# Edge-MLP stage: PSUM banks reassigned between feature transposes and row results, with the PE and DVE loops unrolled by 24

A Trainium2 kernel in raw Bass, reviewed for correctness before it was run.

## The reference

~~~python
import numpy as np
import jax
import jax.numpy as jnp
def _softmax(x, axis=-1):
    return jax.nn.softmax(x, axis=axis)
def _gelu(x):
    return jax.nn.gelu(x, approximate=True)
def _silu(x):
    return jax.nn.silu(x)
def _sigmoid(x):
    return jax.nn.sigmoid(x)
def _layernorm(x, axis=-1, eps=1e-05):
    m = jnp.mean(x, axis=axis, keepdims=True)
    v = jnp.var(x, axis=axis, keepdims=True)
    return (x - m) / jnp.sqrt(v + eps)
def _scatter_add(tgt, idx, src, axis=0):
    return tgt.at[idx].add(src)
def _segment_sum(src, seg, n):
    return jax.ops.segment_sum(src, seg, n)
kernel_name = 'mk_gnn_preln_d2_gnn_r32_00f11a'
def setup_inputs(seed: int=0):
    np.random.seed(seed)
    _w = jnp.asarray
    def _rec_inputs():
        import jax
        import jax.numpy as jnp
        _gk = jax.random.key(seed)
        x = -8.776e-05 + 1 * jax.random.normal(jax.random.fold_in(_gk, 1), (3125, 256), jnp.float32)
        _s = jax.random.randint(jax.random.fold_in(_gk, 2), (25000,), 0, 3125, jnp.int32)
        _d = jax.random.randint(jax.random.fold_in(_gk, 3), (25000,), 0, 3125, jnp.int32)
        _loop = jnp.arange(3125, dtype=jnp.int32)
        src = jnp.concatenate([_s, _d, _loop])
        dst = jnp.concatenate([_d, _s, _loop])
        _o = jnp.argsort(dst, stable=True)
        src = src[_o]
        dst = dst[_o]
        edge_attr_64 = jax.random.uniform(jax.random.fold_in(_gk, 12), (53125, 64), jnp.float32, 0.0, 1)
        edge_weight = jax.random.uniform(jax.random.fold_in(_gk, 14), (53125,), jnp.float32, 0.0, 0.999995)
        return (x, src, dst, edge_attr_64, edge_weight)
    x, src, dst, edge_attr_64, edge_weight = _rec_inputs()
    def _L0_gnn_setup():
        import jax, jax.numpy as jnp
        import numpy as np
        N = 625
        E = 7500
        H = 256
        NH = 8
        HD = H // NH
        NRBF = 64
        EPS = 1e-05
        key = jax.random.key(seed)
        ks = jax.random.split(key, 20)
        s = 0.05
        return {'x': jax.random.normal(ks[0], (N, H), jnp.float32), 'edge_index': jax.random.randint(ks[1], (2, E), 0, N, dtype=jnp.int64), 'rbf': jax.random.uniform(ks[2], (E, NRBF), jnp.float32), 'cutoff': jax.random.uniform(ks[3], (E,), jnp.float32), 'w1': jax.random.normal(ks[4], (NRBF, H), jnp.float32) * s, 'b1': jnp.zeros((H,), jnp.float32), 'w2': jax.random.normal(ks[5], (H, H), jnp.float32) * s, 'b2': jnp.zeros((H,), jnp.float32), 'ln_w': jnp.ones((H,), jnp.float32), 'ln_b': jnp.zeros((H,), jnp.float32), 'wq': jax.random.normal(ks[6], (H, H), jnp.float32) * s, 'bq': jnp.zeros((H,), jnp.float32), 'wk': jax.random.normal(ks[7], (H, H), jnp.float32) * s, 'bk': jnp.zeros((H,), jnp.float32), 'wv': jax.random.normal(ks[8], (H, H), jnp.float32) * s, 'bv': jnp.zeros((H,), jnp.float32), 'wo': jax.random.normal(ks[9], (H, H), jnp.float32) * s, 'bo': jnp.zeros((H,), jnp.float32), 'gate': jnp.array([0.1], jnp.float32)}
    _L0_gnn_all = _L0_gnn_setup()
    _L0_gnn_in = {k: v for k, v in _L0_gnn_all.items() if k in ('w1', 'b1', 'w2', 'b2', 'ln_w', 'ln_b', 'wq', 'bq', 'wk', 'bk', 'wv', 'bv', 'wo', 'bo', 'gate')}
    del _L0_gnn_all
    def _L1_gnn_setup():
        import jax, jax.numpy as jnp
        import numpy as np
        N_NODES = 3125
        N_EDGES = 50000
        IN_FEATS = 256
        OUT_FEATS = 64
        NHEAD = 4
        ALPHA = 0.2
        key = jax.random.key(seed)
        k1, k2, k3, k4, k5, k6 = jax.random.split(key, 6)
        stdv_w = np.sqrt(6.0 / (IN_FEATS + OUT_FEATS * NHEAD))
        stdv_a = np.sqrt(6.0 / (NHEAD + OUT_FEATS))
        return {'x': jax.random.normal(k1, (N_NODES, IN_FEATS), dtype=jnp.float32), 'W': jax.random.uniform(k2, (IN_FEATS, OUT_FEATS * NHEAD), minval=-stdv_w, maxval=stdv_w, dtype=jnp.float32), 'a_l': jax.random.uniform(k3, (1, NHEAD, OUT_FEATS), minval=-stdv_a, maxval=stdv_a, dtype=jnp.float32), 'a_r': jax.random.uniform(k4, (1, NHEAD, OUT_FEATS), minval=-stdv_a, maxval=stdv_a, dtype=jnp.float32), 'row': jax.random.randint(k5, (N_EDGES,), 0, N_NODES, dtype=jnp.int32), 'col': jax.random.randint(k6, (N_EDGES,), 0, N_NODES, dtype=jnp.int32)}
    _L1_gnn_all = _L1_gnn_setup()
    _L1_gnn_in = {k: v for k, v in _L1_gnn_all.items() if k in ('W', 'a_l', 'a_r')}
    del _L1_gnn_all
    return {'x': x, 'src': src, 'dst': dst, 'edge_attr_64': edge_attr_64, 'edge_weight': edge_weight, 'L0_gnn_w1': _L0_gnn_in['w1'], 'L0_gnn_b1': _L0_gnn_in['b1'], 'L0_gnn_w2': _L0_gnn_in['w2'], 'L0_gnn_b2': _L0_gnn_in['b2'], 'L0_gnn_ln_w': _L0_gnn_in['ln_w'], 'L0_gnn_ln_b': _L0_gnn_in['ln_b'], 'L0_gnn_wq': _L0_gnn_in['wq'], 'L0_gnn_bq': _L0_gnn_in['bq'], 'L0_gnn_wk': _L0_gnn_in['wk'], 'L0_gnn_bk': _L0_gnn_in['bk'], 'L0_gnn_wv': _L0_gnn_in['wv'], 'L0_gnn_bv': _L0_gnn_in['bv'], 'L0_gnn_wo': _L0_gnn_in['wo'], 'L0_gnn_bo': _L0_gnn_in['bo'], 'L0_gnn_gate': _L0_gnn_in['gate'], 'L1_gnn_W': _L1_gnn_in['W'], 'L1_gnn_a_l': _L1_gnn_in['a_l'], 'L1_gnn_a_r': _L1_gnn_in['a_r']}
def reference(x, src, dst, edge_attr_64, edge_weight, L0_gnn_w1, L0_gnn_b1, L0_gnn_w2, L0_gnn_b2, L0_gnn_ln_w, L0_gnn_ln_b, L0_gnn_wq, L0_gnn_bq, L0_gnn_wk, L0_gnn_bk, L0_gnn_wv, L0_gnn_bv, L0_gnn_wo, L0_gnn_bo, L0_gnn_gate, L1_gnn_W, L1_gnn_a_l, L1_gnn_a_r):
    import jax
    import jax.numpy as jnp
    def _L0_gnn_ref(x, edge_index, rbf, cutoff, w1, b1, w2, b2, ln_w, ln_b, wq, bq, wk, bk, wv, bv, wo, bo, gate):
        import jax, jax.numpy as jnp
        import numpy as np
        N = 625
        E = 7500
        H = 256
        NH = 8
        HD = H // NH
        NRBF = 64
        EPS = 1e-05
        row, col = (edge_index[0], edge_index[1])
        n = x.shape[0]
        mu = jnp.mean(x, axis=-1, keepdims=True)
        var = jnp.mean((x - mu) ** 2, axis=-1, keepdims=True)
        xn = (x - mu) * jax.lax.rsqrt(var + EPS) * ln_w + ln_b
        w_phys = (jax.nn.silu(rbf @ w1 + b1) @ w2 + b2) * cutoff[:, None]
        msg_phys = xn[col] * w_phys
        Q = (xn @ wq + bq).reshape(n, NH, HD)
        K = (xn @ wk + bk).reshape(n, NH, HD)
        V = (xn @ wv + bv).reshape(n, NH, HD)
        q_e, k_e, v_e = (Q[row], K[col], V[col])
        scores = jnp.sum(q_e * k_e, axis=-1) / np.sqrt(HD)
        scores = scores * cutoff[:, None]
        attn = jax.nn.softmax(scores, axis=1)
        msg_attn = (attn[..., None] * v_e).reshape(-1, H)
        combined = msg_phys + gate * msg_attn
        aggr = jax.ops.segment_sum(combined, row, num_segments=n)
        return x + aggr @ wo + bo
    def _L1_gnn_ref(x, W, a_l, a_r, row, col):
        import jax, jax.numpy as jnp
        import numpy as np
        N_NODES = 3125
        N_EDGES = 50000
        IN_FEATS = 256
        OUT_FEATS = 64
        NHEAD = 4
        ALPHA = 0.2
        n = x.shape[0]
        h = (x @ W).reshape(n, NHEAD, OUT_FEATS)
        h = jnp.where(jnp.isnan(h), 0.0, h)
        h_l = (a_l * h).sum(-1)
        h_r = (a_r * h).sum(-1)
        e = h_l[row] + h_r[col]
        e = jnp.where(e > 0, e, ALPHA * e)
        m = jax.ops.segment_max(e, row, num_segments=n)
        m = jnp.where(jnp.isfinite(m), m, 0.0)
        ex = jnp.exp(e - m[row])
        denom = jax.ops.segment_sum(ex, row, num_segments=n)
        att = ex / (denom[row] + 1e-16)
        msg = att[:, :, None] * h[col]
        out = jax.ops.segment_sum(msg, row, num_segments=n)
        return out.reshape(n, NHEAD * OUT_FEATS)
    edge_index = jnp.stack([src, dst])
    h = jnp.maximum(_layernorm(x, axis=-1), 0.0)
    x = x + _L0_gnn_ref(h, edge_index, edge_attr_64, edge_weight, L0_gnn_w1, L0_gnn_b1, L0_gnn_w2, L0_gnn_b2, L0_gnn_ln_w, L0_gnn_ln_b, L0_gnn_wq, L0_gnn_bq, L0_gnn_wk, L0_gnn_bk, L0_gnn_wv, L0_gnn_bv, L0_gnn_wo, L0_gnn_bo, L0_gnn_gate)
    h = jnp.maximum(_layernorm(x, axis=-1), 0.0)
    x = x + _L1_gnn_ref(h, L1_gnn_W, L1_gnn_a_l, L1_gnn_a_r, src, dst)
    return x
_drawn_inputs = setup_inputs
def setup_inputs(seed=0):
    import zlib
    import numpy as np
    out = dict(_drawn_inputs(seed))
    spreads = {'L0_gnn_b1': (0.0, 0.1),
     'L0_gnn_b2': (0.0, 0.1),
     'L0_gnn_ln_w': (1.0, 0.2),
     'L0_gnn_ln_b': (0.0, 0.1),
     'L0_gnn_bq': (0.0, 2.0),
     'L0_gnn_bk': (0.0, 2.0),
     'L0_gnn_bv': (0.0, 0.741),
     'L0_gnn_bo': (0.0, 0.1)}
    factors = {'L0_gnn_wq': 6.764, 'L0_gnn_wk': 6.803}
    for name, (base, spread) in spreads.items():
        noise = np.random.default_rng([zlib.crc32(name.encode()), seed]).standard_normal(out[name].shape)
        drawn = base * np.exp(spread * noise) if base else spread * noise
        out[name] = jnp.asarray(drawn.astype(out[name].dtype))
    for name, factor in factors.items():
        out[name] = (out[name] * factor).astype(out[name].dtype)
    return out
~~~

## The kernel before

This version passed the check below.

Parts that the change does not touch are left out, as marked.

~~~python
from contextlib import ExitStack
import numpy as np
import concourse.bass as bass
from concourse import mybir
ALU = mybir.AluOpType
ACT = mybir.ActivationFunctionType
AX = mybir.AxisListType
DVE = mybir.EngineType.DVE
PE = mybir.EngineType.PE
ACT_ENGINE = mybir.EngineType.Activation
F32 = mybir.dt.float32
BF16 = mybir.dt.bfloat16
I32 = mybir.dt.int32
P = 128
EPS = 1e-5
BIG = 2.0 ** 100
NEW = 2.0 ** 110
FAR = 2.0 ** 120
SLOPE = 0.2
TINY = 1e-16
AHEAD = 2
class Step:
    def __init__(self, k, u, unroll, total):
        self.k, self.u, self.unroll, self.total = k, u, unroll, total
    def back(self, d):
# ... lines 26 to 33 left out
    def slot(self, ring):
        return self.u % ring
    def turn(self, ring):
        return self.k * (self.unroll // ring) + self.u // ring
def run(eng, total, unroll, lag, body):
    head = min(-(-(lag + max(unroll, 4)) // unroll), total // unroll)
    tail = total // unroll
    def turn(k, steps):
        for u in range(steps):
            body(Step(k, u, unroll, total))
# ... lines 44 to 50 left out
def gnn_kernel(nc, x, src, dst, edge_attr_64, edge_weight, w1, b1, w2, b2, ln_w, ln_b, wq, bq, wk, bk,
               wv, bv, wo, bo, gate, W, a_l, a_r, out):
    N, H = x.shape
    E, RBF = edge_attr_64.shape
# ... lines 55 to 57 left out
    HE = HD1 + 1
    NT = -(-N // P)
    NLAST = N - (NT - 1) * P
    COLS = 16
    NBLK = -(-E // (P * COLS))
    CC = NBLK * COLS
    REST = E - (NBLK - 1) * P * COLS
    RP, RR = REST // COLS, REST % COLS
    QUADS = CC // 4
    GJ = 2
    GE = GJ * P
    NG = (E + NT * (GE - 1)) // GE
    NG = -(-NG // 4) * 4
    NS = NG * GE
    MINUSED = -(-E // GE)
    REC = H + 4
    KVX = 3 * H
    HR = NH1 * HE
    HP = HR + NH1
    ROW1 = HP + 3 * NH1 // 2
    SKIP = 65536.0
    BG = 4
    NB = NG // BG
    ME = BG + 1
    PARTS = 3 * NH1
    FIRST_SCANS = 8
    FIRST_H = 12
    COUNT_AT = -(-(NT - FIRST_SCANS) // 2)
    OFFS_AT = COUNT_AT + 1
    ZEROS = -(-NT // (NT - 1 - OFFS_AT))
    BE = BG * GJ * P
    RT = NG * GJ // 4
    assert RT <= P
    assert NS < SKIP and N < NT * P and QUADS % 8 == 0 and NT % 5 == 0 and NT % 4 == 1
    rec_dram = nc.dram_tensor("sorted_edges", [NS + NT * GE, REC], F32, kind="Internal").ap()
    kvx_dram = nc.dram_tensor("node_kvx", [N + 1, KVX], F32, kind="Internal").ap()
    row1_dram = nc.dram_tensor("node_row1", [N + 1, ROW1], F32, kind="Internal").ap()
    rows_dram = nc.dram_tensor("sorted_rows", [NG * GJ, P], BF16, kind="Internal").ap()
    with ExitStack() as ctx:
        def sb(name, shape, dt=F32):
            return ctx.enter_context(nc.sbuf_tensor(name, shape, dt))
        def sem(name):
            return ctx.enter_context(nc.semaphore(name))
# ... lines 101 to 210 left out
        behind = NT * (H + NH1 * HE)
        oneh = work[:, behind:behind + 8 * GJ * P].rearrange("p (s c n) -> p s c n", s=8, c=GJ)
        behind += 8 * GJ * P
        onehT = work[:, behind:behind + 2 * GJ * P].rearrange("p (s c n) -> p s c n", s=2, c=GJ)
# ... lines 215 to 230 left out
        hme = sb("hme", [P, BG * GJ, 2, NH1])
        mdiff = sb("mdiff", [P, 2, NH1])
        mscale = sb("mscale", [P, 2, NH1])
        ez = sb("ez", [P, BG * GJ, NH1])
        el = sb("el", [P, BG * GJ, NH1])
        es = sb("es", [P, BG * GJ, NH1])
        em = sb("em", [P, 2, BG * GJ, NH1])
        ew = sb("ew", [P, 2, BG * GJ, NH1])
        idxC = sb("idxC", [P, 4, BG, GJ], I32)
        srcC = sb("srcC", [P, 4, BG, GJ])
        selcol = sb("selcol", [P, NH1])
        sel = sb("sel", [P, NH1, P], BF16)
        ps = ctx.enter_context(nc.psum_tensor("ps", [P, 8, 512], F32))
        tr = (ps[:, 0, 0:2 * P], ps[:, 7, 0:2 * P])
        trh = ps[0:PARTS, 0, :]
        agg1 = (ps[:, 5, 0:NH1 * HE], ps[:, 7, 0:NH1 * HE])
        S = {}
        def s(name):
            if name not in S:
                S[name] = sem(name)
            return S[name]
        block = ctx.enter_context(nc.Block())
        def alone(eng):
            eng.sem_inc(s("waited_" + ("pool" if eng is nc.gpsimd else "dve")), 1)
        def tiles_of(eng, k, lag, count=8):
            _, values = nc.values_load_multi_w_load_instructions(
                gt_i[0:1, bass.ds(k * 8 + (16 - lag), count)], engines=(eng,), min_val=0, max_val=NT - 1,
                skip_runtime_bounds_check_because="the table's values are bounded by the minimum with NT - 1")
            return values
        def tiles16(eng, k, lag, half):
            _, values = nc.values_load_multi_w_load_instructions(
                gt_i[0:1, bass.ds(k * 16 + (16 - lag + 8 * half), 8)], engines=(eng,), min_val=0, max_val=NT - 1,
                skip_runtime_bounds_check_because="the table's values are bounded by the minimum with NT - 1")
            return values
        def rows_in(r):
            return s(f"kvx_in{r}") if r < 8 else s(f"scattered{r - 8}")
        def rows_bc_in(r):
            return s(f"rec_in{r}")
        ROWS_BC = 16 * (NG // 8)
        def rows_base(r):
            return 32 * (NG // 8) if r < 8 else 16 * 4 * (QUADS // 8)
        def batch(st):
            return Step(st.k, st.u // BG, 16 // BG, NB)
        def pair(st):
            return Step(st.k, st.u // 2, 8, NG // 2)
        def heads_of(rows, st):
            return rows[:, st.slot(4), :].rearrange("p (h d) -> p h d", d=HE)[:, :, 0:HD1]
        def kvx_g(st):
            r = st.slot(8)
            return kvx_low[:, r, :, :] if r < 4 else kvx_high[:, r - 4, :, :]
        def row_bc(v, n):
            return v.partition_broadcast(P)
        @block.sync
        def _(sp):
# ... lines 285 to 309 left out
            for half in range(2):
                sp.dma_start(w1_sb[half * RBF:(half + 1) * RBF, :], w1[:, :]).then_inc(s("w_in"), 16)
            with nc.allow_non_contiguous_dma(reason="256 values, once"):
                sp.dma_start(b1_sb[:, :], b1.rearrange("(c p) -> p c", p=P)).then_inc(s("w_in"), 16)
# ... lines 314 to 320 left out
            def load_rbf(st):
                if not st.first(2):
                    sp.wait_ge(s("rbf_used"), 4 * st.n - 4)
                sp.dma_start(rbf[:, st.slot(2), :, :],
                             edge_attr_64[bass.ds(st.n * (P * COLS), P * COLS), :].rearrange(
                                 "(p j) n -> p j n", j=COLS)).then_inc(s(f"rbf_in{st.slot(2)}"), 16)
            for i in range(2):
                load_rbf(Step(0, i, 2, NBLK - 1))
# ... lines 329 to 356 left out
            for r in range(8):
                sp.wait_ge(s(f"scattered{r}"), 16 * 4 * (QUADS // 8))
            def load_rec(st):
                if not st.first(8):
# ... lines 361 to 396 left out
        def _(pool):
# ... lines 398 to 422 left out
            def affine(st):
# ... lines 424 to 426 left out
                alone(pool)
                pool.tensor_tensor(xn, xn, lnw_bc[:, :], ALU.mult).then_inc(s("xn_w"), 1)
                pool.wait_ge(s("xn_w"), i + 1)
                alone(pool)
                pool.tensor_tensor(xn, xn, lnb_bc[:, :], ALU.add).then_inc(s("xn_ready"), 1)
            for i in range(FIRST_H):
                residual(Step(i // 5, i % 5, 5, NT))
# ... lines 434 to 455 left out
            for r in range(8):
                pool.wait_ge(s(f"scattered{r}"), 16 * 4 * (QUADS // 8))
            def last_row(st, ring):
                return N if st.first(ring) else N - 1
# ... lines 460 to 511 left out
        def _(act):
# ... lines 513 to 524 left out
            def node0(st):
                b = st.back(2)
                if b.real():
                    act.wait_ge(s("xn_tr"), b.n + 1)
                    if not b.first(2):
                        act.wait_ge(s("qkv_mm"), b.n - 1)
                    act.copy(xnT[:, b.slot(2), :, :], tr[b.slot(2)].rearrange(
                        "p (c e) -> p c e", c=2)).then_inc(s("xnT"), 1)
                if st.real():
                    i, r = st.n, st.slot(4)
                    if not st.first(4):
                        act.wait_ge(s(f"kvx_out{r}"), 16 * st.turn(4))
                    act.activation(kvx_st[:, r, 2 * H:3 * H], hq[:, bass.ds(i, 1), :].rearrange("p a n -> p (a n)"),
                                   ACT.Identity, bias=nmr[:, bass.ds(i, 1)], scale=rstd[:, bass.ds(i, 1)]).then_inc(
                                       s("xn_norm"), 1)
            run(act, NT, 4, 2, node0)
            act.wait_ge(s("pos_ready"), 1)
            def mlp(st):
                if st.real():
                    if not st.first(8):
                        act.wait_ge(s(f"scattered{st.slot(8)}"), 64 * st.turn(8))
                    act.copy(idxA[:, st.slot(8), :], pos_i[:, bass.ds(st.n * 4, 4)]).then_inc(s("idxA_ready"), 1)
                c = st.back(2)
# ... lines 548 to 556 left out
                if c.real():
                    act.wait_ge(s("metaA_ready"), c.n + 1)
                    for t in range(2):
                        act.wait_ge(s("recA_ready"), 2 * c.n + t + 1)
                        for i in (2 * t, 2 * t + 1):
                            row = recA[:, c.slot(8), i, :]
# ... lines 563 to 576 left out
            def layer0(f):
                if f.real():
                    r8 = f.slot(8)
                    act.wait_ge(s(f"rec_in{r8}"), 16 * f.turn(8) + 16)
                    if not f.first(8):
                        act.wait_ge(s(f"kvx_in{r8}"), 32 * f.turn(8))
                    act.copy(idxB[:, r8, :], recB[:, r8, :, H + 2]).then_inc(s("idxB_ready"), 1)
                    act.copy(srcB[:, r8, :], recB[:, r8, :, H + 1]).then_inc(s("srcB_ready"), 1)
                    act.copy(meta_s[:, bass.ds(f.n, 1), :, :].rearrange("p a c n -> p (a c) n"),
                             recB[:, r8, :, H + 1:H + 3]).then_inc(s("meta_s"), 1)
                st = f.back(AHEAD)
                e = st.back(4)
# ... lines 589 to 601 left out
                if c.real():
# ... lines 603 to 605 left out
                    r = c.slot(2)
                    act.copy(onehT[:, r, :, :], tr[r].rearrange("p (c e) -> p c e", c=GJ)).then_inc(s("onehT0"), 1)
                a = st.back(3)
                if a.real():
# ... lines 610 to 623 left out
            act.wait_ge(s("rows_mm"), 1)
            act.copy(rows_t[0:RT, :, :].rearrange("p q e -> p (q e)"), ps[0:RT, 3, :]).then_inc(s("rows_t"), 1)
            act.wait_ge(s("var"), 3)
            act.activation(rstd[:, :], rstd[:, :], ACT.Sqrt).then_inc(s("std"), 1)
            act.wait_ge(s("nmr"), 3)
            def node1(st):
# ... lines 630 to 643 left out
                if c.real():
                    act.wait_ge(s("w_mm"), c.n + 1)
                    if not c.first(4):
                        act.wait_ge(s(f"row1_out{c.slot(4)}"), 16 * c.turn(4))
                        act.wait_ge(s("hl_ready"), c.n - 3)
                    act.copy(heads_of(row1, c), ps[:, 1 + c.slot(2), 0:H].rearrange("p (h d) -> p h d", d=HD1)).then_inc(
                        s("h2c"), 1)
            run(act, NT, 4, 2, node1)
# ... lines 652 to 663 left out
            def layer1(st):
                g, b = st.u % BG, batch(st)
                if g == 0:
# ... lines 667 to 669 left out
                    if b.real():
                        act.wait_ge(rows_bc_in(b.slot(4)), ROWS_BC + 16 * b.turn(4) + 16)
                        if not b.first(2):
                            act.wait_ge(s("hr_mm"), BG * b.n - BG)
# ... lines 674 to 722 left out
        def _(dve):
# ... lines 724 to 728 left out
            dve.wait_ge(s("iota"), 3)
            dve.tensor_scalar(ident[:, :], iota1[:, :], row_no[:, 0:1], None, ALU.is_equal).then_inc(s("ident"), 1)
            dve.tensor_scalar(ident_b[:, :], iota1[:, :], row_no[:, 0:1], None, ALU.is_equal).then_inc(s("ident"), 1)
            dve.tensor_scalar(minus_b[:, :], iota1[:, :], row_no[:, 0:1], -1.0, ALU.is_equal, ALU.mult).then_inc(
                s("sel"), 1)
            dve.tensor_scalar(far_row[:, :], row_no[:, :], -BIG, None, ALU.mult).then_inc(s("sel"), 1)
            dve.tensor_scalar(upper[:, :], iota1[:, :], row_no[:, 0:1], None, ALU.is_gt).then_inc(s("ident"), 1)
            dve.wait_ge(s("ident"), 3)
            link(dve.reduce_sum(selcol[:, :], ident[:, 0:PARTS].rearrange("p (a h) -> p h a", h=NH1), axis=AX.X))
            dve.wait_ge(s("const"), 1)
            for h in range(NH1):
                dve.tensor_scalar(sel[:, h, :], ones[:, :], selcol[:, h:h + 1], None, ALU.mult).then_inc(s("sel"), 1)
            def tile(t, i):
                return t[:, bass.ds(i, 1), :].rearrange("p a n -> p (a n)")
            def aggregate(turn):
                dve.wait_ge(s("row_stats"), turn * NT)
                for i in range(NT):
                    ins = dve.bn_aggr(mv[:, i, :], st6[:, i, :])
                link(ins)
            def stats(turn, source, ready):
                def one(st):
                    if ready is not None:
# ... lines 751 to 810 left out
            def node0(st):
                i, r = st.n, st.slot(2)
                dve.wait_ge(s("qkv_mm"), i + 1)
                dve.tensor_tensor(kvx_st[:, st.slot(4), 0:2 * H], ps[:, 1 + r, :], bqkv[:, 0:2 * H],
                                  ALU.add).then_inc(s("kv_ready"), 1)
                dve.wait_ge(s("xh"), i + 1)
                dve.tensor_tensor(tile(hq, i), ps[:, 3 + r, 0:H], bqkv[:, 2 * H:3 * H], ALU.add).then_inc(
                    s("q_ready"), 1)
            dve.wait_ge(s("w_in"), 16 * 19)
            for i in range(NT):
                node0(Step(i // 4, i % 4, 4, NT))
                if i < COUNT_AT:
                    for b in range(FIRST_SCANS + 2 * i, min(FIRST_SCANS + 2 * i + 2, NT)):
# ... lines 824 to 827 left out
                elif i == OFFS_AT:
                    offsets()
                else:
                    for b in range(ZEROS * (i - OFFS_AT - 1), min(ZEROS * (i - OFFS_AT), NT)):
                        added.append(slots_of(b))
                        if b >= 2:
                            dve.wait_ge(s("slot_steps"), max(added[b], added[b - 2]))
                            added[b] = step(dve.tensor_tensor(rank[:, b % 2, :], rank[:, b % 2, :], rank[:, b, :], ALU.add))
            dve.wait_ge(s("slot_steps"), added[NT - 1])
            link(dve.tensor_tensor(pos_f[:, :], rank[:, 0, :], rank[:, 1, :], ALU.add))
            dve.scalar_tensor_tensor(pos_i[:, :], pos_f[:, :], -1.0, tile_f[:, :], ALU.add, ALU.add).then_inc(
                s("pos_ready"), 1)
            def mlp(st):
                if st.real():
                    r = st.slot(2)
                    dve.wait_ge(s("rbf_used"), st.n + 1)
                    if not st.first(2):
                        dve.wait_ge(s("hid_mm"), st.n - 1)
                    dve.tensor_copy(rbfT[:, r, :, :], tr[r].rearrange(
                        "p (c e) -> p c e", c=2)).then_inc(s("rbfT"), 1)
                st = st.back(2)
                if st.real():
                    r = st.slot(8)
                    if not st.first(8):
                        dve.wait_ge(s(f"scattered{r}"), 64 * st.turn(8))
                    dve.tensor_copy(recA[:, r, :, H:REC], meta_in[:, bass.ds(st.n * 4, 4), :]).then_inc(
                        s("metaA_ready"), 1)
                    for t in range(2):
                        dve.wait_ge(s("row_mm"), 2 * st.n + t + 1)
                        dve.tensor_tensor(recA[:, r, 2 * t:2 * t + 2, 0:H],
                                          ps[:, 5 + t, :].rearrange("p (c n) -> p c n", c=2),
                                          b2_bc[:, :].unsqueeze(1).to_broadcast([P, 2, H]),
                                          ALU.add).then_inc(s("recA_ready"), 1)
            dve.wait_ge(s("meta_in"), 4)
            run(dve, QUADS, 8, 2, mlp)
            for b in range(2):
                dve.tensor_scalar(ended[:, b, :], iota_g[:, :], gend[:, b:b + 1], None, ALU.is_ge).then_inc(s("ended"), 1)
            for b in range(2, NT):
                dve.wait_ge(s("ended"), b - 1)
                dve.scalar_tensor_tensor(ended[:, b % 2, :], iota_g[:, :], gend[:, b:b + 1], ended[:, b % 2, :],
                                         ALU.is_ge, ALU.add).then_inc(s("ended"), 1)
            dve.wait_ge(s("ended"), NT)
            link(dve.tensor_tensor(gt_f[:, :], ended[:, 0, :], ended[:, 1, :], ALU.add))
            dve.wait_ge(s("gt_fill"), 1)
            dve.tensor_scalar(gt_i[:, 16:16 + NG], gt_f[:, :], float(NT - 1), None, ALU.min).then_inc(s("gt_ready"), 1)
            dve.wait_ge(s("gt_ready"), 1)
            dve.tensor_tensor(xs[:, :, :], xs[:, :, :], bo_bc[:, :].unsqueeze(1).to_broadcast([P, NT, H]),
                              ALU.add).then_inc(s("xhb"), 1)
            dve.memset(acc0[:, :, :], 0.0).then_inc(s("acc0_zero"), 1)
            dve.wait_ge(s("acc0_zero"), 1)
# ... lines 878 to 880 left out
            def layer0(st):
                a, b, c = st.back(3), st.back(4), st.back(6)
                if a.real():
                    ra, na = a.slot(2), a.n
                    dve.wait_ge(s("qe_ready"), na + 1)
                    dve.wait_ge(s(f"kvx_in{a.slot(8)}"), 32 * a.turn(8) + 32)
                    dve.tensor_tensor(prod[:, :, :], ps[:, 1 + ra, :].rearrange("p (c n) -> p c n", c=GJ),
                                      kvx_g(a)[:, :, 0:H], ALU.mult).then_inc(s("qk"), 1)
                if b.real():
# ... lines 890 to 903 left out
                if c.real():
# ... lines 905 to 907 left out
                    dve.wait_ge(s("agg0_ready"), c.n + 1)
                    dve.tensor_tensor(acc, acc, ps[:, 3 + c.slot(2), 0:H], ALU.add).then_inc(s("acc0_done"), 1)
                if b.real():
                    dve.wait_ge(s("prec"), nb + 1)
# ... lines 912 to 925 left out
            def node1(st):
                if st.real():
                    i = st.n
                    dve.wait_ge(s("wo_mm"), i + 1)
                    dve.tensor_tensor(tile(xs, i), tile(xs, i), ps[:, 1 + st.slot(2), 0:H], ALU.add).then_inc(s("x1"), 1)
                st = st.back(1)
                if st.real():
# ... lines 933 to 988 left out
            link(dve.memset(apart[:, :, 0, 1:ME], -FAR))
            def top(b, last):
                r = b.slot(2)
                dve.wait_ge(s("gmax"), last.n + 1)
                dve.tensor_tensor(seen[:, :, :, :], gmx[:, r, :, :].unsqueeze(2).to_broadcast([P, NH1, ME, ME]),
                                  apart[:, bass.ds(b.n, 1), :, :].to_broadcast([P, NH1, ME, ME]),
# ... lines 995 to 997 left out
                dve.wait_ge(s("mfw"), b.n + 1)
                dve.wait_ge(s("hl_set"), last.n + 1)
                if not b.first(2):
                    dve.wait_ge(s("hm_mm"), b.n - 1)
# ... lines 1002 to 1019 left out
            def layer1(st):
# ... lines 1021 to 1048 left out
                if g == 2 and e.real():
                    q, r = e.slot(4), e.slot(2)
                    spread = ps[:, 6, 0:BG * GJ * 2 * PARTS].rearrange("p (c m q h) -> p c m h q", m=2, q=3, h=NH1)
                    rows = row1_g[:, BG * q:BG * q + BG, :, :].rearrange("p s c n -> p (s c) n")
                    dve.wait_ge(s("hm_mm"), e.n + 1)
# ... lines 1054 to 1068 left out
                if m.real():
# ... lines 1070 to 1074 left out
                    dve.tensor_tensor(msg1[:, m.slot(2), :, :].rearrange("p c (h d) -> p c h d", d=HE),
                                      row1_g[:, m.slot(16), :, 0:HR].rearrange("p c (h d) -> p c h d", d=HE),
                                      ew[:, batch(m).slot(2), GJ * gm:GJ * gm + GJ, :].unsqueeze(3).to_broadcast(
                                          [P, GJ, NH1, HE]), ALU.mult).then_inc(s("msg1_ready"), 1)
                if g == BG - 1 and st.real():
                    top(b, st)
            run(dve, NG, 16, 10, layer1)
            dve.wait_ge(s("acc1_done"), NG)
            accv = acc1.rearrange("p t (h d) -> p t h d", d=HE)
            link(dve.tensor_scalar(den[:, :, :], accv[:, :, :, HD1], TINY, None, ALU.add))
            link(dve.reciprocal(den[:, :, :], den[:, :, :]))
            spans = [(i, min(i + 4, NT)) for i in range(0, NT, 4)]
            def scale(i, j):
                v = accv[:, i:j, :, 0:HD1]
                dve.tensor_tensor(v, v, den[:, i:j, :].unsqueeze(3).to_broadcast([P, j - i, NH1, HD1]),
                                  ALU.mult).then_inc(s("out_scaled"), 1)
            scale(*spans[0])
            for n, (i, j) in enumerate(spans):
                if n + 1 < len(spans):
                    scale(*spans[n + 1])
                dve.wait_ge(s("out_scaled"), n + 1)
                x_t = xs[:, i:j, :].rearrange("p t (h d) -> p t h d", d=HD1)
                dve.tensor_tensor(x_t, x_t, accv[:, i:j, :, 0:HD1], ALU.add).then_inc(s("out_ready"), j - i)
        @block.tensor
        def _(pe):
            def transposes(r, a, b, done):
                pe.transpose(tr[r][:, 0:P], a, ident[:, :])
                pe.transpose(tr[r][:, P:2 * P], b, ident[:, :]).then_inc(done, 1)
            pe.wait_ge(s("ident"), 3)
            pe.wait_ge(s("w_in"), 16 * 19)
            def node0(st):
                if st.real():
                    i, r = st.n, st.slot(2)
                    pe.wait_ge(s("xn_ready"), i + 1)
                    if not st.first(2):
                        pe.wait_ge(s("xnT"), i - 1)
                    xn = kvx_st[:, st.slot(4), 2 * H:3 * H]
                    transposes(r, xn[:, 0:P], xn[:, P:2 * P], s("xn_tr"))
                st = st.back(1)
                if st.real():
                    i, r = st.n, st.slot(2)
                    pe.wait_ge(s("xnT"), i + 1)
                    if not st.first(2):
                        pe.wait_ge(s("q_ready"), i - 1)
                    for c in range(2):
                        pe.matmul(ps[:, 1 + r, :], xnT[:, r, c, :], wqkv[:, c, 0:2 * H], start=c == 0, stop=c == 1)
                    for c in range(2):
                        ins = pe.matmul(ps[:, 3 + r, 0:H], xnT[:, r, c, :], wqkv[:, c, 2 * H:3 * H],
                                        start=c == 0, stop=c == 1)
                    ins.then_inc(s("qkv_mm"), 1)
            for i in range(NT + 1):
                node0(Step(i // 4, i % 4, 4, NT))
                if i == OFFS_AT + 1:
                    pe.wait_ge(s("cnt_ready"), 1)
                    pe.wait_ge(s("const"), 3)
                    pe.matmul(ps[:, 5, 0:NT], ones[:, :], cnt[:, :], start=True, stop=True)
                    pe.matmul(ps[:, 5, NT:2 * NT], upper[:, :], cnt[:, :], start=True, stop=True).then_inc(s("cnt_mm"), 1)
            pe.wait_ge(s("q_ready"), NT)
            def mlp8(k2, u):
                st = Step(k2, u, 8, QUADS)
                q = st
                if q.real():
                    n, r = q.n, q.slot(2)
                    par, qq = u // 4 % 2, u % 4
                    if qq == 0:
                        last = isinstance(k2, int) and n == QUADS - 4
                        pe.wait_ge(s(f"rbf_in{par}"), k2 * 16 + 16 + (16 if last else 0))
                    if not q.first(2):
                        pe.wait_ge(s("rbfT"), n - 1)
                    transposes(r, rbf[:, par, 4 * qq:4 * qq + 2, :].rearrange("p c n -> p (c n)"),
                               rbf[:, par, 4 * qq + 2:4 * qq + 4, :].rearrange("p c n -> p (c n)"), s("rbf_used"))
                mlp_rest(st)
            def mlp_rest(st):
                st1 = st.back(1)
                if st1.real():
                    n, r = st1.n, st1.slot(2)
                    pe.wait_ge(s("rbfT"), n + 1)
                    if not st1.first(2):
                        pe.wait_ge(s("hidT"), 2 * n - 2)
                    for m in range(2):
                        for half in range(2):
                            rows = slice(half * RBF, (half + 1) * RBF)
                            ins = pe.matmul(ps[:, 1 + 2 * r + half, m * 256:m * 256 + 256],
                                            w1_sb[rows, m * P:(m + 1) * P],
                                            rbfT[rows, r, :, :].rearrange("p c e -> p (c e)"),
                                            start=True, stop=True)
                    ins.then_inc(s("hid_mm"), 1)
                st2 = st.back(2)
                if st2.real():
                    n, r = st2.n, st2.slot(2)
                    pe.wait_ge(s("hidT"), 2 * n + 2)
                    for t in range(2):
                        if not st2.first(1):
                            pe.wait_ge(s("recA_ready"), 2 * n + t - 1)
                        for half in range(2):
                            for m in range(2):
                                ins = pe.matmul(ps[:, 5 + t, half * H:(half + 1) * H],
                                                hidT[:, r, m, half, t * P:(t + 1) * P], w2_sb[:, m, :],
                                                start=m == 0, stop=m == 1)
                        ins.then_inc(s("row_mm"), 1)
            run8(pe, QUADS, mlp8)
            pe.wait_ge(s("recA_ready"), 2 * QUADS)
            pe.wait_ge(s("hidT"), 2 * QUADS)
            pe.wait_ge(s("gt_ready"), 1)
            def one_hot_T(st, made, copied, done):
                n, r, r8 = st.n, st.slot(2), st.slot(8)
                pe.wait_ge(made, n + 1)
                if not st.first(2):
                    pe.wait_ge(copied, n - 1)
                transposes(r, oneh[:, r8, 0, :], oneh[:, r8, 1, :], done)
            def layer0(st):
                a = st.back(1)
                if a.real():
                    one_hot_T(a, s("oneh0"), s("onehT0"), s("oneh_tr0"))
                if st.u == 0:
                    q_tiles[2] = tiles_of(PE, st.k, 2)
                c = st.back(5)
                if c.real():
                    n, r, r8 = c.n, c.slot(2), c.slot(8)
                    pe.wait_ge(s("msgP_ready"), n + 1)
                    if not c.first(2):
                        pe.wait_ge(s("acc0_done"), n - 1)
                    for j in range(GJ):
                        pe.matmul(ps[:, 3 + r, 0:H], oneh[:, r8, j, :], msgP[:, r, j, :], start=j == 0, stop=False)
                    pe.wait_ge(s("msgA_ready"), n + 1)
                    for j in range(GJ):
                        ins = pe.matmul(ps[:, 3 + r, 0:H], oneh[:, r8, j, :], msgA[:, r, j, :], start=False,
                                        stop=j == GJ - 1)
                    ins.then_inc(s("agg0_ready"), 1)
                b = st.back(2)
                if b.real():
# ... lines 1206 to 1210 left out
                    for j in range(GJ):
                        ins = pe.matmul(ps[:, 1 + r, j * H:(j + 1) * H], onehT[:, r, j, :],
                                        hq[:, bass.ds(t, 1), :].rearrange("p a n -> p (a n)"), start=True, stop=True)
                    ins.then_inc(s("qe_ready"), 1)
            q_tiles = {}
            run(pe, NG, 8, 7, layer0)
            pe.wait_ge(s("acc0_done"), NG)
            def proj(src_of, tr_ready, copied, tr_done, w, mm_done, bank_free):
                def body(st):
                    if st.real():
                        i, r = st.n, st.slot(2)
                        if tr_ready is not None:
                            pe.wait_ge(tr_ready, i + 1)
                        if not st.first(2):
                            pe.wait_ge(copied, i - 1)
                        v = src_of(st)
                        transposes(r, v[0], v[1], tr_done)
                    st = st.back(1)
                    if st.real():
                        i, r = st.n, st.slot(2)
                        pe.wait_ge(copied, i + 1)
                        if not st.first(2):
                            pe.wait_ge(bank_free, i - 1)
                        for c in range(2):
                            ins = pe.matmul(ps[:, 1 + r, 0:H], aT[:, r, c, :], w[:, c, :], start=c == 0,
                                            stop=c == 1)
                        ins.then_inc(mm_done, 1)
                return body
            def h2_of(st):
                return h2[:, st.slot(2), 0:P], h2[:, st.slot(2), P:2 * P]
            def transpose_acc(st):
                i = st.n
# ... lines 1243 to 1245 left out
            for q in range(4):
                ins = pe.transpose(ps[0:RT, 3, q * P:(q + 1) * P], row_no_s[:, q * RT:(q + 1) * RT], ident[:, :])
            ins.then_inc(s("rows_mm"), 1)
            body = proj(transpose_acc, None, s("aT"), s("a_tr"), wo_sb, s("wo_mm"), s("x1"))
            for i in range(NT + 1):
                body(Step(i // 2, i % 2, 2, NT))
            pe.wait_ge(s("x1"), NT)
            run(pe, NT, 4, 1, proj(h2_of, s("h2"), s("h2T"), s("h2_tr"), W_sb, s("w_mm"), s("h2c")))
            pe.wait_ge(s("h2c"), NT)
            pe.wait_ge(s("sel"), NH1)
            pe.wait_ge(s("sel"), NH1 + 2)
            def layer1(st):
                if st.u % 2 == 0 and st.real():
                    if not st.first(2):
                        pe.wait_ge(s("hrT"), pair(st).n)
                    for g in range(2):
                        r16 = st.slot(16) + g
                        pe.wait_ge(rows_in(r16), rows_base(r16) + 32 * st.turn(16) + 32)
                        for j in range(GJ):
                            c = (g * GJ + j) * P
# ... lines 1266 to 1270 left out
                if b.real():
# ... lines 1272 to 1277 left out
                    at_h = g % 2 * GJ * P
                    for half in range(2):
                        pe.matmul(ps[:, bank + half, :].rearrange("p (h e) -> p h e", h=2), minus_b[:, :],
                                  mask.unsqueeze(1).to_broadcast([P, 2, GJ * P]), start=True, stop=False)
                        for h in range(2):
                            ins = pe.matmul(ps[:, bank + half, h * GJ * P:(h + 1) * GJ * P],
                                            sel[:, 2 * half + h, :],
                                            hrT[:, pair(b).slot(2), at_h:at_h + GJ * P],
                                            start=False, stop=h == 1)
                    ins.then_inc(s("hr_mm"), 1)
                if b.u % BG == 1 and e.real():
                    pe.wait_ge(s("onehT1"), e.n + 1)
                    pe.wait_ge(s("hm_ready"), e.n + 1)
                    if not e.first(1):
                        pe.wait_ge(s("hm_sum"), e.n)
                    for c in range(BG * GJ):
                        ins = pe.matmul(ps[:, 6, c * 2 * PARTS:(c + 1) * 2 * PARTS],
                                        onehT1[:, e.slot(4), c * P:(c + 1) * P],
                                        hmx_high[:, e.slot(2), 1 + c // GJ, :], start=True, stop=True)
                    ins.then_inc(s("hm_mm"), 1)
                d = st.back(13)
                if d.real():
                    n, r, r16 = d.n, d.slot(2), d.slot(16)
                    pe.wait_ge(s("oneh1"), n + 1)
                    pe.wait_ge(s("msg1_ready"), n + 1)
                    if not d.first(2):
                        pe.wait_ge(s("acc1_done"), n - 1)
                    for j in range(GJ):
                        ins = pe.matmul(agg1[r], oneh1[:, r16, j, :], msg1[:, r, j, :],
                                        start=j == 0, stop=j == GJ - 1)
                    ins.then_inc(s("agg1_ready"), 1)
            run(pe, NG, 16, 13, layer1)
def run8(eng, total, body):
    for u in range(8):
        body(0, u)
    with eng.Fori(1, total // 8 - 1) as k:
        for u in range(8):
            body(k, u)
    for t in range(total // 8 * 8 - 8, total + 2):
        body(t // 8, t % 8)
_INS = ["x", "src", "dst", "edge_attr_64", "edge_weight", "L0_gnn_w1", "L0_gnn_b1", "L0_gnn_w2", "L0_gnn_b2",
        "L0_gnn_ln_w", "L0_gnn_ln_b", "L0_gnn_wq", "L0_gnn_bq", "L0_gnn_wk", "L0_gnn_bk", "L0_gnn_wv",
        "L0_gnn_bv", "L0_gnn_wo", "L0_gnn_bo", "L0_gnn_gate", "L1_gnn_W", "L1_gnn_a_l", "L1_gnn_a_r"]
def kernel(**inputs):
    import concourse.bacc as _bacc
    from concourse.bass_utils import run_bass_kernel_spmd as _run
    nc = _bacc.Bacc("TRN2", target_bir_lowering=False, num_devices=1)
    arrays, args = {}, []
    for name in _INS:
        a = np.ascontiguousarray(inputs[name])
        arrays[f"in_{name}"] = a
        args.append(nc.dram_tensor(f"in_{name}", a.shape, mybir.dt.from_np(a.dtype), kind="ExternalInput").ap())
    shape = inputs["x"].shape
    o = nc.dram_tensor("out_0", shape, F32, kind="ExternalOutput").ap()
    gnn_kernel(nc, *args, o)
# ... lines 1333 to 1335 left out
~~~

## The change

The edge MLP's second matmul writes its row results into PSUM, and the DVE adds the bias and moves them to `recA`. The change gives those results a ring of three banks (5, 6, 7) in place of two, so the tensor engine can run further ahead of the DVE. Bank 7 is freed by keeping the transposes of the edge features in bank 0 alone. Both engines now walk the 104 quads with `run(..., QUADS, 24, 2, mlp)`, since 24 is a multiple of every ring in use, and the private loop helper `run8` goes away.

~~~diff
--- before.py
+++ after.py
@@ -242,8 +242,11 @@
         sel = sb("sel", [P, NH1, P], BF16)
         ps = ctx.enter_context(nc.psum_tensor("ps", [P, 8, 512], F32))
         tr = (ps[:, 0, 0:2 * P], ps[:, 7, 0:2 * P])
         trh = ps[0:PARTS, 0, :]
+        rbf_tr = ps[:, 0, 0:2 * P]
+        def row_bank(st, t):
+            return ps[:, 5 + (2 * st.u + t) % 3, :]
         agg1 = (ps[:, 5, 0:NH1 * HE], ps[:, 7, 0:NH1 * HE])
         S = {}
         def s(name):
             if name not in S:
@@ -842,9 +845,9 @@
                     r = st.slot(2)
                     dve.wait_ge(s("rbf_used"), st.n + 1)
                     if not st.first(2):
                         dve.wait_ge(s("hid_mm"), st.n - 1)
-                    dve.tensor_copy(rbfT[:, r, :, :], tr[r].rearrange(
+                    dve.tensor_copy(rbfT[:, r, :, :], rbf_tr.rearrange(
                         "p (c e) -> p c e", c=2)).then_inc(s("rbfT"), 1)
                 st = st.back(2)
                 if st.real():
                     r = st.slot(8)
@@ -854,13 +857,13 @@
                         s("metaA_ready"), 1)
                     for t in range(2):
                         dve.wait_ge(s("row_mm"), 2 * st.n + t + 1)
                         dve.tensor_tensor(recA[:, r, 2 * t:2 * t + 2, 0:H],
-                                          ps[:, 5 + t, :].rearrange("p (c n) -> p c n", c=2),
+                                          row_bank(st, t).rearrange("p (c n) -> p c n", c=2),
                                           b2_bc[:, :].unsqueeze(1).to_broadcast([P, 2, H]),
                                           ALU.add).then_inc(s("recA_ready"), 1)
             dve.wait_ge(s("meta_in"), 4)
-            run(dve, QUADS, 8, 2, mlp)
+            run(dve, QUADS, 24, 2, mlp)
             for b in range(2):
                 dve.tensor_scalar(ended[:, b, :], iota_g[:, :], gend[:, b:b + 1], None, ALU.is_ge).then_inc(s("ended"), 1)
             for b in range(2, NT):
                 dve.wait_ge(s("ended"), b - 1)
@@ -1096,11 +1099,11 @@
                 x_t = xs[:, i:j, :].rearrange("p t (h d) -> p t h d", d=HD1)
                 dve.tensor_tensor(x_t, x_t, accv[:, i:j, :, 0:HD1], ALU.add).then_inc(s("out_ready"), j - i)
         @block.tensor
         def _(pe):
-            def transposes(r, a, b, done):
-                pe.transpose(tr[r][:, 0:P], a, ident[:, :])
-                pe.transpose(tr[r][:, P:2 * P], b, ident[:, :]).then_inc(done, 1)
+            def transposes(into, a, b, done):
+                pe.transpose(into[:, 0:P], a, ident[:, :])
+                pe.transpose(into[:, P:2 * P], b, ident[:, :]).then_inc(done, 1)
             pe.wait_ge(s("ident"), 3)
             pe.wait_ge(s("w_in"), 16 * 19)
             def node0(st):
                 if st.real():
@@ -1108,9 +1111,9 @@
                     pe.wait_ge(s("xn_ready"), i + 1)
                     if not st.first(2):
                         pe.wait_ge(s("xnT"), i - 1)
                     xn = kvx_st[:, st.slot(4), 2 * H:3 * H]
-                    transposes(r, xn[:, 0:P], xn[:, P:2 * P], s("xn_tr"))
+                    transposes(tr[r], xn[:, 0:P], xn[:, P:2 * P], s("xn_tr"))
                 st = st.back(1)
                 if st.real():
                     i, r = st.n, st.slot(2)
                     pe.wait_ge(s("xnT"), i + 1)
@@ -1129,20 +1132,19 @@
                     pe.wait_ge(s("const"), 3)
                     pe.matmul(ps[:, 5, 0:NT], ones[:, :], cnt[:, :], start=True, stop=True)
                     pe.matmul(ps[:, 5, NT:2 * NT], upper[:, :], cnt[:, :], start=True, stop=True).then_inc(s("cnt_mm"), 1)
             pe.wait_ge(s("q_ready"), NT)
-            def mlp8(k2, u):
-                st = Step(k2, u, 8, QUADS)
+            def mlp(st):
                 q = st
                 if q.real():
                     n, r = q.n, q.slot(2)
-                    par, qq = u // 4 % 2, u % 4
+                    par, qq = q.u // 4 % 2, q.u % 4
                     if qq == 0:
-                        last = isinstance(k2, int) and n == QUADS - 4
-                        pe.wait_ge(s(f"rbf_in{par}"), k2 * 16 + 16 + (16 if last else 0))
-                    if not q.first(2):
-                        pe.wait_ge(s("rbfT"), n - 1)
-                    transposes(r, rbf[:, par, 4 * qq:4 * qq + 2, :].rearrange("p c n -> p (c n)"),
+                        last = isinstance(q.k, int) and n == QUADS - 4
+                        pe.wait_ge(s(f"rbf_in{par}"), q.turn(8) * 16 + 16 + (16 if last else 0))
+                    if not q.first(1):
+                        pe.wait_ge(s("rbfT"), n)
+                    transposes(rbf_tr, rbf[:, par, 4 * qq:4 * qq + 2, :].rearrange("p c n -> p (c n)"),
                                rbf[:, par, 4 * qq + 2:4 * qq + 4, :].rearrange("p c n -> p (c n)"), s("rbf_used"))
                 mlp_rest(st)
             def mlp_rest(st):
                 st1 = st.back(1)
@@ -1163,26 +1165,26 @@
                 if st2.real():
                     n, r = st2.n, st2.slot(2)
                     pe.wait_ge(s("hidT"), 2 * n + 2)
                     for t in range(2):
-                        if not st2.first(1):
-                            pe.wait_ge(s("recA_ready"), 2 * n + t - 1)
+                        if t == 1 and not st2.first(1) or not st2.first(2):
+                            pe.wait_ge(s("recA_ready"), 2 * n + t - 2)
                         for half in range(2):
                             for m in range(2):
-                                ins = pe.matmul(ps[:, 5 + t, half * H:(half + 1) * H],
+                                ins = pe.matmul(row_bank(st2, t)[:, half * H:(half + 1) * H],
                                                 hidT[:, r, m, half, t * P:(t + 1) * P], w2_sb[:, m, :],
                                                 start=m == 0, stop=m == 1)
                         ins.then_inc(s("row_mm"), 1)
-            run8(pe, QUADS, mlp8)
+            run(pe, QUADS, 24, 2, mlp)
             pe.wait_ge(s("recA_ready"), 2 * QUADS)
             pe.wait_ge(s("hidT"), 2 * QUADS)
             pe.wait_ge(s("gt_ready"), 1)
             def one_hot_T(st, made, copied, done):
                 n, r, r8 = st.n, st.slot(2), st.slot(8)
                 pe.wait_ge(made, n + 1)
                 if not st.first(2):
                     pe.wait_ge(copied, n - 1)
-                transposes(r, oneh[:, r8, 0, :], oneh[:, r8, 1, :], done)
+                transposes(tr[r], oneh[:, r8, 0, :], oneh[:, r8, 1, :], done)
             def layer0(st):
                 a = st.back(1)
                 if a.real():
                     one_hot_T(a, s("oneh0"), s("onehT0"), s("oneh_tr0"))
@@ -1223,9 +1225,9 @@
                             pe.wait_ge(tr_ready, i + 1)
                         if not st.first(2):
                             pe.wait_ge(copied, i - 1)
                         v = src_of(st)
-                        transposes(r, v[0], v[1], tr_done)
+                        transposes(tr[r], v[0], v[1], tr_done)
                     st = st.back(1)
                     if st.real():
                         i, r = st.n, st.slot(2)
                         pe.wait_ge(copied, i + 1)
@@ -1306,16 +1308,8 @@
                         ins = pe.matmul(agg1[r], oneh1[:, r16, j, :], msg1[:, r, j, :],
                                         start=j == 0, stop=j == GJ - 1)
                     ins.then_inc(s("agg1_ready"), 1)
             run(pe, NG, 16, 13, layer1)
-def run8(eng, total, body):
-    for u in range(8):
-        body(0, u)
-    with eng.Fori(1, total // 8 - 1) as k:
-        for u in range(8):
-            body(k, u)
-    for t in range(total // 8 * 8 - 8, total + 2):
-        body(t // 8, t % 8)
 _INS = ["x", "src", "dst", "edge_attr_64", "edge_weight", "L0_gnn_w1", "L0_gnn_b1", "L0_gnn_w2", "L0_gnn_b2",
         "L0_gnn_ln_w", "L0_gnn_ln_b", "L0_gnn_wq", "L0_gnn_bq", "L0_gnn_wk", "L0_gnn_bk", "L0_gnn_wv",
         "L0_gnn_bv", "L0_gnn_wo", "L0_gnn_bo", "L0_gnn_gate", "L1_gnn_W", "L1_gnn_a_l", "L1_gnn_a_r"]
 def kernel(**inputs):
~~~

## The check

The check is the build for the chip, then a run in the instruction-level simulator with its race detector on. The run must end, and the outputs must be finite and agree with the reference within bounds. The ways it can end:

A. it passes
B. a data race: two accesses to the same memory (SBUF, PSUM or DRAM) that nothing orders, a PSUM bank conflict among them
C. a semaphore race: a wait that different increments can meet, or an increment or clear that is not ordered with a wait and can change what the wait sees
D. deadlock or hang: instructions wait on each other for ever, whether the build finds the cycle, the simulator stops, or the run times out
E. NaN or inf turns up in an output or on the way
F. wrong values: finite, but they differ from the reference by more than the check allows
G. a read of memory that was never written or still holds another tile's data, or an access out of bounds
H. the build refuses the kernel: no space, an operand or instruction that the hardware rules do not allow, or a check of the builder such as low-precision accumulation
I. the chip stops the program with an error

## The review, before the run

Sizes: E = 53125 gives NBLK = 26 and QUADS = 104. With unroll 24 and lag 2, `head` is min(2, 4) = 2 and `tail` is 4. Steps 0–47 are therefore static, k = 2 and 3 form the loop (48–95), and the last turn has 8 + 2 = 10 steps. Part of `run` is not shown. Other callers already leave a remainder (NT = 25 by 4, NG = 232 by 16), so that path is exercised.

**Row banks, the riskiest place.** Number the results m = 2n + t. The bank is `5 + (2 * st.u + t) % 3`. One turn advances 2u by 48, a multiple of 3, so u and n give the same bank. PE uses `st2` and DVE uses its own `st.back(2)`, both with unroll 24, so they agree. ACT's loop is unchanged and is seen reading `recA` in SBUF, not these banks.

Result m overwrites m-3, so it needs `recA_ready` ≥ m-2, which is exactly `2 * n + t - 2`. The guard `t == 1 and not st2.first(1) or not st2.first(2)` skips m = 0, 1, 2. It waits for 1 at m = 3 and for 2 at m = 4, which is right. DVE's `row_mm` wait of 2n+t+1 still matches one increment per t.

**Bank 0.** Transposes of quad n overwrite quad n-1. `if not q.first(1): pe.wait_ge(s("rbfT"), n)` requires copies 0..n-1 to be done. DVE reads after `rbf_used` ≥ n+1. One buffer is therefore fully ordered, with no PE write against a DVE read.

**Entry to the stage.** Banks 0 and 7 were last read by ACT's `xnT` copies. PE has waited for `xnT` ≥ 25 in `node0`. Banks 5 and 6 are first written by m = 0 and 1, as before, and bank 7 by m = 2.

**Exit.** `recA_ready` ≥ 208 covers banks 5–7, and `rbfT` ≥ 104 (the wait for quad 103) covers bank 0. The first `one_hot_T` writes into `tr[0]` and `tr[1]` are safe. Later users of banks 5 and 7 (`agg1`) come after these waits.

**Deadlock.** PE step n now needs the copy of n-1 before its transposes. The hidden matmul in that same step already needed it. That copy needs transposes n-1, hidden results up to n-3, and DVE step n-2, whose row results for n-4 come from PE step n-2. The row wait at step n reaches at most result 2(n-3), which DVE handles in step n-1 from rows PE issued in its own step n-1. The scatter waits go eight quads further back. No cycle appears.

**`rbf_in`.** `par = q.u // 4 % 2` holds because a turn is six blocks. `q.turn(8)` is 3k + u//8 = n//8, which equals the old `k2`. The last block is n = 100, in the static tail (k = 4, u = 4). It waits for 12·16 + 16 + 16 = 224, as before.

**Other rings.** Slots 2 and 8 divide 24. `64 * st.turn(8)` on `scattered{r}` stays n//8 across `back(2)`. `rbfT` has two slots, guarded by `hid_mm` ≥ n-1, unchanged.

**PSUM bits.** Each half of a row bank still opens with `start=m == 0` and closes before the other half begins. The second start clears the bank's bits, not data, as the Trainium skill's PSUM page says, so the finished half survives. All 512 columns are written before DVE reads them.

**Shapes and numerics.** `rbf_tr` is [128, 256], `row_bank` is [128, 512], and the rearranges fit. The arithmetic is unchanged.

**Build.** Every visible call of `transposes` now passes an access pattern. `run8` took a `body(k, u)` callback, and its only visible caller was the replaced one. Code left out of view could still name it. The longer PE loop body, with more wait values held in registers, is the other build risk. Neither has a concrete sign of failure.

The least trusted place is the three-bank ring with its uneven first waits, and it closes on the numbers.

Chances: A 92%, B 2%, C 1%, D 1%, E 0.5%, F 1%, G 0.5%, H 1.5%, I 0.5%.

Forecast: A.

## The result

The version passed the check. It also gave the right result on a Trainium2 chip.

## Why

The riskiest place is the three-bank ring for the row results. Number the results m = 2n + t. PE writes `row_bank(st2, t)` and DVE reads `row_bank(st, t)`, both through `5 + (2 * st.u + t) % 3`. The bank is computed from u, not n, so it is a ring only if a turn advances 2u by a multiple of 3. With 24 steps a turn it advances 48. Both engines were moved to `run(..., QUADS, 24, 2, mlp)`, so they name the same bank for the same result.

Result m reuses the bank of m-3. `pe.wait_ge(s("recA_ready"), 2 * n + t - 2)` asks for m-2 increments, which are results 0 to m-3. DVE raises `recA_ready` on the instruction that reads the bank, so the read has finished before PE writes again. The guard on that wait only drops values of zero or less: m = 0, 1, 2 give -2, -1 and 0. In the other direction DVE waits for `row_mm` at 2n + t + 1.

A small slip here would have been to keep 8 steps a turn. Result 11 (u = 5, t = 1) then falls in bank 7, and result 12 (next turn, u = -2 after `back(2)`, t = 0) falls in bank 7 too. Result 15 (u = 7, t = 1) then falls in bank 5, and result 16 (next turn, u = 0, t = 0) falls in bank 5 too. The wait before result 12 asks only for 10, so PE could write bank 7 while DVE still reads result 11. That is a data race and a PSUM bank conflict (not run). Moving only one of the two engines to 24 would have made them disagree on the bank after the first turn (not run).

Bank 0 is now a single buffer for the feature transposes. The old wait, n - 1 copies, fits two buffers. The new `pe.wait_ge(s("rbfT"), n)` asks for the copies of quads 0 to n-1. With the old value left in place, PE could overwrite quad n-1 before DVE had copied it (not run).

The stronger wait closes no cycle. On PE, the transposes of quad n stand just before `mlp_rest`, whose `st1` is quad n-1 and which already waited for the same `rbfT` count. DVE makes that copy in its step n-1, which needs transposes from PE step n-1 and hidden results from PE step n-2. The row wait in PE step n reaches at most result 2(n-3). DVE takes that one in its step n-1, from rows PE issued in its own step n-1. Each of these chains leads to earlier PE steps.

The counters tied to blocks of eight also survive the new turn length. `q.u // 4 % 2` is right because a turn holds six blocks of four, an even number. `q.turn(8)` is 3k + u // 8, which equals n // 8. The last block, n = 100, is k = 4, u = 4, so it waits on `rbf_in1` for 12 · 16 + 32 = 224, as before. A turn of 12 would suit the bank ring but break both: three blocks flip the parity, and 12 // 8 loses half a turn (not run).

The stage's edges hold. PE has waited for all 25 `xnT` copies before bank 7 is written here. Afterwards `recA_ready` at `2 * QUADS` and the `rbfT` wait for quad 103 free banks 5 to 7 and bank 0 for `one_hot_T` and later users.

The pass and the chip result settle that this version is right on the inputs that were run. They do not show that the third bank saves time. No run with one of these waits weakened is shown, so the failures described for the slips are reasoned from the code. The body of `run` is partly left out and those of `back` and `first` wholly, and the static, loop and tail split is taken from `head`, `tail` and the other callers.

## On a chip

Little is left open on correctness for the inputs run, since this version also gave the right result on a Trainium2 chip. The run shown does not speak to speed or to other timings; the Trainium skill's page on PSUM says that two engines meeting in one bank and quadrant raise an error and spoil data, and here the semaphore waits quoted above exclude that in the changed code.

## The review in hindsight

The forecast was right. The deciding step was to number the row results and check both halves of the ring: "One turn advances 2u by 48, a multiple of 3, so u and n give the same bank", then "Result m overwrites m-3, so it needs `recA_ready` ≥ m-2". The first half shows that the bank formula is a ring at all; the second shows that the wait matches its length.

The treatment of bank 0 was equally to the point: one buffer, one full wait, and the observation that the hidden matmul of the same step already needed that copy. This narrows the deadlock question to whether the copy of quad n-1 needs anything from PE step n, and the review traced that it does not.

One emphasis could have been wider. The review closed by naming the three-bank ring with its "uneven first waits" as the least trusted place, and that guard only skips waits on zero or negative counts. The dependence on 24 being a multiple of both 3 and 8, which the review also checked, could have been named beside it.

## What to carry to other kernels

When a ring index is computed from the step within a turn, check that the turn's advance is a multiple of the ring length, on every engine that uses the ring. Then check that the wait before reuse is at least the result number, counted from zero, minus the ring length, plus one, on a counter that the reader raises once per result when its read is done. When an unroll changes, recompute every parity and turn count derived from it, the last partial block included. When a double buffer becomes single, raise its wait by one if the reader raises the counter once per use, shorten the guard that skips the first waits to match (here `first(2)` became `first(1)`), and retrace the chain of waits for a cycle.
